# A change to a kernel

A Trainium2 kernel in raw Bass. Each change is traced through the code before it is run; then its result is given, and at the end why.

## The inputs

The reference program's inputs, by name, type and shape:

~~~text
x: float32 [1, 256, 256, 128]
L0_conv_mask: float32 [1, 256, 256]
L0_conv_ln_w: float32 [128]
L0_conv_ln_b: float32 [128]
L0_conv_w_tri: float32 [128, 4]
L0_conv_w_q: float32 [128, 128]
L0_conv_w_k: float32 [128, 128]
L0_conv_w_v: float32 [128, 128]
L0_conv_w_g: float32 [128, 128]
L0_conv_b_g: float32 [128]
L0_conv_w_o: float32 [128, 128]
L0_conv_b_o: float32 [128]
L1_conv_in_proj_w: float32 [512, 128]
L1_conv_conv_w: float32 [256, 1, 3, 3]
L1_conv_conv_b: float32 [256]
L1_conv_x_proj_w: float32 [4, 40, 256]
L1_conv_dt_projs_w: float32 [4, 256, 8]
L1_conv_dt_projs_b: float32 [4, 256]
L1_conv_A_logs: float32 [1024, 16]
L1_conv_Ds: float32 [1024]
L1_conv_ln_w: float32 [256]
L1_conv_ln_b: float32 [256]
L1_conv_out_proj_w: float32 [128, 256]
~~~

## The kernel

This version passes the check below. Parts that the changes do not touch are left out, as marked.

~~~python
from contextlib import ExitStack
import concourse.bass as bass
from concourse import mybir
P = 128
ALU = mybir.AluOpType
ACT = mybir.ActivationFunctionType
F32 = mybir.dt.float32
BF16 = mybir.dt.bfloat16
def wait(eng, sem, value):
    if not (isinstance(value, int) and value <= 0):
        eng.wait_ge(sem, value)
def turns(n, h, more=0):
    return (n - h) * 8 + 16 * more
def layer0(nc, T, N):
    HD, NH = 32, 4
    NT = N // P
# ... lines 17 to 20 left out
    with ExitStack() as ctx:
        def sb(name, shape, dt=F32):
            return ctx.enter_context(nc.sbuf_tensor(name, shape, dt))
# ... lines 24 to 34 left out
        with ExitStack() as c:
            CH, TOK = 2 * N // P, P
            xin = c.enter_context(nc.sbuf_tensor("xin", [P, 2, TOK, P], F32))
            st = c.enter_context(nc.sbuf_tensor("gst", [P, 32, CH, 6], F32))
            mvg = c.enter_context(nc.sbuf_tensor("mvg", [P, 32, 2], F32))
# ... lines 40 to 95 left out
        with ExitStack() as c:
# ... lines 97 to 100 left out
            xh = c.enter_context(nc.sbuf_tensor("xh", [P, BUFS, W2, P], F32))
            bs = c.enter_context(nc.sbuf_tensor("bs", [P, BUFS, W2, 6], F32))
            mv0 = c.enter_context(nc.sbuf_tensor("mv0", [P, BUFS, W2, 2], F32))
            sd = c.enter_context(nc.sbuf_tensor("sd", [P, BUFS, W2], F32))
# ... lines 105 to 110 left out
            pt = c.enter_context(nc.psum_tensor("pt", [P, 2, 512], F32))
# ... lines 112 to 142 left out
            with nc.Block() as block:
# ... lines 144 to 187 left out
                def _(dve):
                    dve.wait_ge(s_w, 32)
                    nc.vector.tensor_scalar(mk[:], mk[:], 1.0, 1e9, ALU.subtract, ALU.mult).then_inc(s_m, 1)
# ... lines 191 to 200 left out
                    def turn(t, h, stages):
                        m = (h - 1) % BUFS
                        if "new" in stages:
# ... lines 204 to 206 left out
                            last.then_inc(s_bn, 1)
# ... lines 208 to 210 left out
                        if "new" in stages:
                            dve.wait_ge(s_bn, t * 2 + 1)
                            nc.vector.memset(held0[:], 0.0)
                            for a in range(W2):
                                last = nc.vector.bn_aggr(mv0[:, h, a], bs[:, h, a])
                            last.then_inc(s_bn, 1)
                        if "mid" in stages:
                            dve.wait_ge(s_rc, t)
                            for a in range(W2):
                                last = nc.vector.tensor_scalar(xh[:, m, a], xh[:, m, a], mv0[:, m, a, 0:1], sd[:, m, a:a + 1],
                                                               ALU.subtract, ALU.mult)
                            last.then_inc(s_ln, 1)
                    pairs(dve, turn)
                @block.scalar
                def _(act):
                    def turn(t, h, stages):
# ... lines 227 to 229 left out
                        if "end" in stages:
                            n, e = t - 2, (h - 2) % BUFS
                            act.wait_ge(s_b, n + 1)
                            wait(act, s_st[e], dmas(n, e))
                            nc.scalar.copy(tr[:, e], pb[:, h % 2]).then_inc(s_tr, 1)
                        if "mid" in stages:
                            n, m = t - 1, (h - 1) % BUFS
                            act.wait_ge(s_t, n + 1)
                            wait(act, s_so[m], dmas(n, m))
# ... lines 239 to 241 left out
                def _(pe):
                    pe.wait_ge(s_w, 32)
                    def turn(t, h, stages):
                        if "end" in stages:
                            pe.wait_ge(s_xo, t - 1)
                            wait(pe, s_tr, t - 3)
                            pe.matmul(pb[:, h % 2], wtri[:], xo[:, (h - 2) % BUFS], start=True, stop=True).then_inc(s_b, 1)
                        if "mid" in stages:
                            m = (h - 1) % BUFS
                            pe.wait_ge(s_ln, t)
                            wait(pe, s_xo, t - 2)
                            for a in range(W2):
                                mm = pe.transpose(pt[:, m % 2, a * P:(a + 1) * P], xh[:, m, a], ident0[:])
                            mm.then_inc(s_t, 1)
                    pairs(pe, turn)
        with ExitStack() as c:
            def sc(name, shape, dt=F32):
                return c.enter_context(nc.sbuf_tensor(name, shape, dt))
            def sem(name):
                return c.enter_context(nc.semaphore(name))
# ... lines 262 to 287 left out
            banks = c.enter_context(nc.psum_tensor("banks", [P, 8, 512], F32))
# ... lines 289 to 321 left out
            with nc.Block() as block:
                @block.sync
                def _(sp):
# ... lines 325 to 329 left out
                    sp.dma_start(bg[:], T["b_g"].partition_broadcast(P)).then_inc(s_w, 16)
# ... lines 331 to 338 left out
                    def turn(r, h, stages):
                        if isinstance(r, int) and r == 0:
                            load_row(0, 0)
                        if "new" in stages and not (isinstance(r, int) and r == N - 1):
                            wait(sp, s_sc, r * NH)
# ... lines 344 to 353 left out
                def _(pe):
                    pe.wait_ge(s_w, 16 * 8)
                    pe.wait_ge(s_ini, 1)
                    def project(r, h):
                        pe.wait_ge(s_xn[h], turns(r, h, 1))
                        wait(pe, s_qe, r)
                        for k in range(2):
                            mm = pe.matmul(ps_qk[:, k * N:(k + 1) * N], wqk[:, k], xn[:, h], start=True, stop=True)
                        mm.then_inc(s_qk, 1)
                        wait(pe, s_ve, r * 2)
                        for a in range(NT):
                            mm = pe.matmul(ps_vg[:, a * 256:(a + 1) * 256], xn[:, h, a * P:(a + 1) * P],
                                           wvg[:].rearrange("p k c -> p (k c)"), start=True, stop=True)
                        mm.then_inc(s_vg, 1)
                    def turned(r, h):
                        for d in range(NH):
                            pe.wait_ge(s_ex, r * NH + (d + 1))
                            for k in range(NT):
                                for a in range(NT):
                                    mm = pe.transpose(banks[:, 2 + d, (k * NT + a) * P:(k * NT + a + 1) * P],
                                                      ss[:, h, d, a, k * P:(k + 1) * P], ident0[:])
                            mm.then_inc(s_tf, 1)
                    def sums(r, h, d):
                        if d == 0:
                            wait(pe, s_gs, r)
                            pe.wait_ge(s_ve, r * 2 + 1)
                        pe.wait_ge(s_ta if d % 2 else s_tv, r * 2 + (d // 2 + 1))
                        for k in range(NT):
                            mm = pe.matmul(ps_o[HD * d:HD * d + HD, 0:N], vv[:, h, k, HD * d:HD * d + HD], pT[:, d, k],
                                           start=(k == 0), stop=(k == NT - 1))
                        if d == NH - 1:
                            mm.then_inc(s_o, 1)
                    def scores(r, h, d):
# ... lines 387 to 389 left out
                        wait(pe, s_ta if d % 2 else s_tv, r * 2 + (d // 2 - 1))
                        for a in range(NT):
# ... lines 392 to 394 left out
                            mm = pe.matmul(dst, ones3[HD * d:HD * d + 3], mrow[HD * d:HD * d + 3, h], start=False, stop=True)
                        mm.then_inc(s_sc, 1)
                    def turn_factors(r):
                        pe.wait_ge(s_dn, r * 2 + 2)
                        wait(pe, s_xe, r - 1)
                        for a in range(NT):
                            mm = pe.transpose(ps_x[:, a * P:(a + 1) * P], den[:, a].rearrange("p h d -> p (h d)"), ident0[:])
                        mm.then_inc(s_gt, 1)
                    def output(r, h):
                        pe.wait_ge(s_gs, r + 1)
                        pe.wait_ge(s_xr[h], turns(r, h, 1))
                        pe.wait_ge(s_fc, min(r + 2, N) if isinstance(r, int) else r + 2)
                        wait(pe, s_xe, r)
                        for a in range(NT):
                            dst = ps_x[:, N + a * P:N + (a + 1) * P]
                            pe.matmul(dst, wo0[:], goT[:, h, a * P:(a + 1) * P], start=True, stop=False)
                            mm = pe.matmul(dst, xr[:, h, a], ident0[:], start=False, stop=True)
                        mm.then_inc(s_xf, 1)
# ... lines 413 to 432 left out
                def _(act):
                    def turn(r, h, stages):
                        if "new" in stages:
                            act.wait_ge(s_qk, r + 1)
                            wait(act, s_sc, r * NH - NH)
# ... lines 438 to 441 left out
                        if "mid" in stages:
                            for d in (1, 3):
                                act.wait_ge(s_tf, r * NH + (d + 1 - NH))
                                wait(act, s_o, r - 1)
                                nc.scalar.copy(pT[:, d].rearrange("p k n -> p (k n)"), banks[:, 2 + d]).then_inc(s_ta, 1)
                        for d in range(NH):
                            if "mid" in stages and d == 1:
                                act.wait_ge(s_gt, r)
                                wait(act, s_gs, r - 1)
                                nc.scalar.copy(fT[:], ps_x[:, 0:N]).then_inc(s_fc, 1)
                            if "new" in stages:
                                act.wait_ge(s_nm, r * NH + (d + 1))
                                for a in range(NT):
                                    last = nc.scalar.activation(ss[:, h, d, a], ss[:, h, d, a], ACT.Exp, bias=nmx[:, h, d, a:a + 1],
                                                                accum_out=se[:, h, a, d:d + 1])
                                last.then_inc(s_ex, 1)
                        if "end" in stages:
                            act.wait_ge(s_xf, r - 1)
                            wait(act, s_out[h], turns(r - 2, h))
                            wait(act, s_bn, r - 3)
# ... lines 462 to 466 left out
                def _(dve):
# ... lines 468 to 470 left out
                    def factors(r, h):
                        dve.wait_ge(s_ex, r * NH + NH)
                        dve.wait_ge(s_ge, r + 1)
                        wait(dve, s_gt, r)
                        nc.vector.scalar_tensor_tensor(out=den[:].rearrange("p a h d -> p (a h) d"),
                                                       in0=ge[:, h].rearrange("p a (h d) -> p (a h) d", h=NH), scalar=1.0,
                                                       in1=se[:, h].rearrange("p a h -> p (a h)").unsqueeze(2).to_broadcast([P, NT * NH, HD]),
                                                       op0=ALU.add, op1=ALU.mult).then_inc(s_dn, 1)
                        dve.wait_ge(s_dn, r * 2 + 1)
                        nc.vector.reciprocal(den[:], den[:]).then_inc(s_dn, 1)
                    def gated(r, h):
                        dve.wait_ge(s_o, r + 1)
                        dve.wait_ge(s_fc, r + 1)
                        wait(dve, s_xf, r - 1)
                        nc.vector.tensor_tensor(goT[:, h], ps_o[:, 0:N], fT[:], ALU.mult).then_inc(s_gs, 1)
                    def turn(r, h, stages):
                        if "new" in stages:
# ... lines 488 to 490 left out
                            nc.vector.tensor_tensor(ge[:, h], vg[:, :, 1], bg[:].unsqueeze(1).to_broadcast([P, NT, P]), ALU.add).then_inc(s_ve, 1)
                        if "mid" in stages:
                            for d in (0, 2):
                                dve.wait_ge(s_tf, r * NH + (d + 1 - NH))
                                wait(dve, s_o, r - 1)
                                nc.vector.tensor_copy(pT[:, d].rearrange("p k n -> p (k n)"), banks[:, 2 + d]).then_inc(s_tv, 1)
                            factors(r - 1, 1 - h)
                        if "new" in stages:
                            for d in range(NH):
                                dve.wait_ge(s_sc, r * NH + (d + 1))
                                nc.vector.memset(held1[:, NH * h + d:NH * h + d + 1], 0.0)
                                for a in range(NT):
                                    last = nc.vector.tensor_tensor_reduce(ss[:, h, d, a], banks[:, 2 + d, a * N:(a + 1) * N], tri[:, a, d],
                                                                          1.0, -3.0e38, ALU.add, ALU.max, mx[:, h, d, a:a + 1])
                                last.then_inc(s_sm, 1)
# ... lines 506 to 515 left out
                    def minus(r, h, d):
                        dve.wait_ge(s_sm, r * NH + (d + 1))
                        nc.vector.tensor_scalar(nmx[:, h, d], mx[:, h, d], -1.0, None, ALU.mult).then_inc(s_nm, 1)
# ... lines 519 to 526 left out
                    nc.vector.tensor_tensor(dv[:], dv[:], dv[:], ALU.mult).then_inc(s_f, 1)
# ... lines 528 to 532 left out
        with ExitStack() as c:
# ... lines 534 to 549 left out
            with nc.Block() as block:
                @block.sync
                def _(sp):
# ... lines 553 to 555 left out
                    def step(k, h):
                        wait(sp, s_n, k - 1)
# ... lines 558 to 569 left out
                def _(dve):
# ... lines 571 to 573 left out
                    def step(k, h):
                        dve.wait_ge(s_x[h], turns(k, h, 1))
                        wait(dve, s_o[h], turns(k, h))
                        nc.vector.tensor_scalar(xb[:, h, :, 1:N + 1], xa[:, h], gm[:], gs[:], ALU.subtract, ALU.mult).then_inc(s_n, 1)
                    chunks(dve, step)
def layer1(nc, T, H, W):
    NB_ROW = W // 32
    NB = (H // 16) * NB_ROW
    KS = (0, 2, 1, 3)
# ... lines 583 to 588 stand in the diff
        def sem(name):
            return ctx.enter_context(nc.semaphore(name))
        dA = ctx.enter_context(nc.psum_tensor("dA", [P, 2, 2, 512], F32))
        yps = ctx.enter_context(nc.psum_tensor("yps", [P, 4, 256], F32))
        cps = ctx.enter_context(nc.psum_tensor("cps", [P, 512], F32))
        misc = ctx.enter_context(nc.psum_tensor("misc", [P, 512], F32))
# ... lines 595 to 597 left out
        selc = sb("selc", [96, NST, P], BF16)
# ... lines 599 to 605 left out
        aneg = sb("aneg", [P, 4, 2, NST])
# ... lines 607 to 616 left out
        xs = sb("xs", [P, 2, 2, 512])
        xdbl = sb("xdbl", [104, 2, 512])
        part = sb("part", [96, 2, 512], BF16)
# ... lines 620 to 634 stand in the diff
        rstd = sb("rstd", [P, 4])
        held = sb("held", [P, 1])
        g = sb("g", [P, 2, 512])
# ... lines 638 to 654 stand in the diff
            s_ld2 = c2.enter_context(nc.semaphore("s_ld2"))
            s_zero = c2.enter_context(nc.semaphore("s_zero1"))
            s_v = c2.enter_context(nc.semaphore("s_v1"))
# ... lines 658 to 661 left out
            with nc.Block() as block:
                @block.sync
                def _(sp):
                    loads = [
# ... lines 666 to 678 left out
                        (selF, T["selc"]),
# ... lines 680 to 688 left out
                @block.vector
                def _(dve):
                    nc.vector.memset(dpw, 0.0).then_inc(s_zero, 1)
# ... lines 692 to 698 stand in the diff
                    for f in range(2):
                        for t in range(9):
                            last = nc.vector.tensor_scalar(tmpw[:, f * 9 + t], win[:, f], cw[:, f, t:t + 1], None, ALU.mult)
                    last.then_inc(s_scaled, 1)
                    nc.vector.tensor_copy(selc[:], selF)
# ... lines 704 to 708 left out
                    nc.vector.tensor_scalar(nident[:], ident[0:96, 0:96], -1.0, None, ALU.mult)
                    dve.wait_ge(s_v, 4)
                    for f in range(2):
                        nc.vector.tensor_scalar(dsd[:, f], ident[:], dsum[:, f:f + 1], None, ALU.mult)
# ... lines 713 to 745 left out
                def _(pe):
# ... lines 747 to 750 left out
                    srcs = [tmpw[:, t] for t in range(18)] + [win[:, 2], win[:, 3]]
                    srcs += [xpw[:, k, f * P:(f + 1) * P] for k in range(4) for f in range(2)]
# ... lines 753 to 758 left out
                        pe.transpose(misc[0:cols, 0:rows], src, ident[0:rows, 0:rows]).then_inc(s_tp, 1)
                        n += 1
        s_dec = sem("s_dec")
# ... lines 762 to 772 stand in the diff
        s_mf = sem("s_mf")
        s_me = sem("s_me")
        s_xg = sem("s_xg")
# ... lines 776 to 787 left out
        JOBS = {}
        for q in range(4):
            kind = "pre" if q == 3 else "own"
# ... lines 791 to 794 left out
            JOBS[DT1[q]] = (kind, "dt", (q + 1) % 4, 1)
        for q, u in enumerate((5, 6)):
            JOBS[u] = ("post", "unpermute", q)
        for q, u in enumerate((12, 13)):
            JOBS[u] = ("post", "turn_back", q)
        JOBS[OUT_AT] = ("post", "out", 0)
        for f, u in enumerate((21, 22)):
            JOBS[u] = ("own", "gate", f)
        TAPS = ((0, 2, 4, 6, 8, 9), (0, 1, 3, 5, 7, 8, 9))
        for f, u in enumerate((24, 29)):
            for t in range(len(TAPS[f]) - 1):
                JOBS[u + t] = ("pre", "conv", f, t)
        for q, u in enumerate((41, 42)):
# ... lines 808 to 814 stand in the diff
            return [JOBS[u] for u in sorted(JOBS) if JOBS[u][0] in kinds and fills(JOBS[u])]
        PRE = order(("pre",))
        FIRST, FULL = order(("pre", "own")), order(("pre", "own", "post"))
        LAST = order(("own", "post"))
        POST = order(("post",))
        class Phase:
            def __init__(self, kinds, jobs, b, before):
                self.kinds, self.jobs, self.b, self.before = kinds, jobs, b, before
            def misc(self, job):
                return self.before + self.jobs.index(job) + 1
            def has(self, job):
                return job is not None and job[0] in self.kinds
# ... lines 827 to 836 left out
        PRO = Phase(("pre",), PRE, -1, 0)
# ... lines 838 to 842 left out
        def row0(b):
            return b // NB_ROW * 8 if not isinstance(b, int) else (b // NB_ROW) * 8
        def col0(b):
            return b % NB_ROW * 32
        with nc.Block() as block:
            @block.sync
            def _(sp):
                def load_xg(b):
                    for s in range(2):
                        for q in range(2):
                            sp.dma_start(xg[:, s, 5 * q:5 * q + 5, :],
                                         xgp[:, bass.ds(row0(b) + (s * (H // 2) + 5 * q), 5), bass.ds(col0(b), 34)]).then_inc(s_xg, 16)
# ... lines 855 to 870 stand in the diff
                            dst = outd[0, bass.ds(row0(b) + s * (H // 2), 8), bass.ds(col0(b) + 8 * w, 8), :]
# ... lines 872 to 893 stand in the diff
                store(NB - 1)
                sp.wait_ge(s_ot, 16 * 8 * NB + 16)
            @block.tensor
            def _(pe):
                def job(ph, j, b):
                    kind, what = j[0], j[1]
                    if what == "conv" and j[3] > 0:
                        pass
                    else:
                        n = ph.misc(j if fills(j) else ("pre", "conv", j[2], len(TAPS[j[2]]) - 2)) - 1
                        if not (isinstance(n, int) and n == 0):
                            pe.wait_ge(s_me, n)
                    if what == "conv":
                        f, slot = j[2], j[3]
                        if f == 0 and slot == 0:
                            pe.wait_ge(s_xg, b * 64 + 64)
                        for t in range(TAPS[f][slot], TAPS[f][slot + 1]):
                            dy, dx = t // 3, t % 3
                            mm = pe.matmul(misc[:, :], wconv[:, f, t], xg[:, :, dy:dy + 8, dx:dx + 32],
                                           start=(t == 0), stop=(t == 8))
                        if t == 8:
                            mm.then_inc(s_mf, 1)
                    elif what == "to_pixels":
                        q = j[2]
                        pe.wait_ge(s_silu, b + 1)
                        for p in range(2):
                            for f in range(2):
                                mm = pe.transpose(misc[:, (2 * p + f) * P:(2 * p + f + 1) * P], xc[:, f, 2 * q + p], ident[:])
                        mm.then_inc(s_mf, 1)
                    elif what == "permute":
                        p = j[2]
                        for f in range(2):
                            mm = pe.matmul(misc[:, f * 256:f * 256 + 256], xcT[:, p, f * P:(f + 1) * P], pfwd[:], start=True, stop=True)
                        mm.then_inc(s_mf, 1)
                    elif what == "xproj":
                        step = j[2]
                        for f in range(2):
                            mm = pe.matmul(misc[0:104, :], wx[:, KS[step], f], xs[:, KS[step] % 2, f],
                                           start=(f == 0), stop=(f == 1))
                        mm.then_inc(s_mf, 1)
                    elif what == "dt":
                        step, f = j[2], j[3]
                        pe.matmul(misc[:, :], wdt[:, KS[step], f], xdbl[:, step % 2], start=True, stop=True).then_inc(s_mf, 1)
# ... lines 937 to 941 left out
                    elif what == "unpermute":
                        q = j[2]
                        pe.wait_ge(s_yout, b * 4 + 4)
                        for p in range(2):
                            for o in range(2):
                                mm = pe.matmul(misc[:, p * 256:p * 256 + 256], pbwd[:, o], yT[:, 2 * q + p, o * 256:o * 256 + 256],
                                               start=(o == 0), stop=(o == 1))
                        mm.then_inc(s_mf, 1)
                    elif what == "turn_back":
# ... lines 951 to 953 left out
                        for f in range(2):
                            for p in range(2):
                                mm = pe.transpose(misc[:, (2 * f + p) * P:(2 * f + p + 1) * P], yp[:, 2 * q + p, f * P:(f + 1) * P], ident[:])
                        mm.then_inc(s_mf, 1)
                    elif what == "out":
                        pe.wait_ge(s_g, b + 1)
                        pe.wait_ge(s_x1w, b + 1)
                        for p in range(4):
# ... lines 962 to 964 left out
                            mm = pe.matmul(dst, x1w[:, p * P:(p + 1) * P], ident[:], start=False, stop=True)
                        mm.then_inc(s_mf, 1)
                def spread_c(ph, u):
                    step = u // NST
                    if u % NST == 0:
                        pe.wait_ge(s_me, ph.misc(("own" if step else "pre", "split", step, 2)))
                    pe.matmul(cps[:, :], selc[:, u % NST], part[:, u // NST % 2], start=True, stop=True).then_inc(s_cb, 1)
                for u in pre_slots:
                    job(PRO, JOBS[u], 0)
                spread_c(PRO, 0)
                def body(ph):
# ... lines 976 to 992 stand in the diff
                        if u in DS_AT:
                            p = DS_AT.index(u)
                            for f in range(2):
                                pe.matmul(yps[:, p, f * P:(f + 1) * P], xs[:, 0, f, p * P:(p + 1) * P], dsd[:, f],
                                          start=False, stop=False, skip_group_check=True)
                        j = JOBS.get(u)
                        if ph.has(j):
                            job(ph, j, {"pre": b + 1, "own": b, "post": b - 1}[j[0]])
                n = phases(pe, body)
                for u in post_slots:
                    job(Phase(("post",), POST, NB, n), JOBS[u], NB - 1)
            @block.scalar
            def _(act):
                def take(ph, j, b):
# ... lines 1007 to 1014 left out
                    elif what == "gate":
                        wait(act, s_g, b)
                        nc.scalar.copy(sz[:, j[2]].rearrange("p w (r x) -> p r w x", x=8),
                                       misc[:].rearrange("p (r w x) -> p r w x", w=4, x=8)).then_inc(s_me, 1)
                    elif what == "permute":
                        p = j[2]
                        wait(act, s_dtu, b * 4)
                        nc.scalar.copy(xs[:, :, :, p * P:(p + 1) * P].rearrange("p o f l -> p f o l"),
                                       misc[:].rearrange("p (f o l) -> p f o l", f=2, o=2)).then_inc(s_me, 1)
                    elif what == "xproj":
# ... lines 1025 to 1031 stand in the diff
                            last = nc.scalar.copy(part[r:r + 32, j[2] % 2], misc[r:r + 32, :])
                        last.then_inc(s_me, 1)
                    elif what == "dt":
# ... lines 1035 to 1037 left out
                        wait(act, s_dt, n)
                        if f == 0:
                            wait(act, s_dtu, n - 1)
# ... lines 1041 to 1052 left out
                def silus(ph, conv, gate):
                    nc.scalar.preload_act_table(ACT.Silu)
                    act.wait_ge(s_me, ph.misc(("pre", "conv", 1, len(TAPS[1]) - 2) if conv else ("own", "gate", 1)))
                    if gate:
                        last = nc.scalar.activation(sz[:], sz[:], ACT.Silu)
                    if conv:
                        last = nc.scalar.activation(xc[:], xc[:], ACT.Silu)
                    last.then_inc(s_silu, 1)
# ... lines 1061 to 1070 left out
                    nc.scalar.activation(rstd[:], rstd[:], ACT.Exp, scale=-0.5).then_inc(s_rs, 1)
                def decay(v, b):
                    step, st = v // NST, v % NST
# ... lines 1074 to 1083 stand in the diff
                        last = nc.scalar.activation(out[:, f, :, lo:hi],
                                                    dtv[:, step % 2, f].rearrange("p (s l) -> p s l", l=P)[:, :, lo:hi],
                                                    ACT.Exp, scale=aneg[:, KS[step], f, st:st + 1])
                    last.then_inc(s_dec, 1)
# ... lines 1088 to 1091 left out
                def order_out(o, b):
                    act.wait_ge(s_y, b * UN + 32 * (o + 1))
                    for h in range(2):
                        nc.scalar.copy(yT[:, 2 * h:2 * h + 2, 256 * o:256 * o + 256],
                                       yps[:, 2 * h:2 * h + 2]).then_inc(s_yout, 1)
                nc.scalar.preload_act_table_set(TABLES)
                for u in pre_slots:
# ... lines 1099 to 1124 stand in the diff
                end = Phase(("post",), POST, NB, n)
                order_out(1, NB - 1)
                for u in post_slots:
                    take(end, JOBS[u], NB - 1)
                    if JOBS[u] == ("post", "unpermute", 1):
# ... lines 1130 to 1132 left out
            def _(dve):
# ... lines 1134 to 1139 left out
                        dve.wait_ge(s_ot, b * 128 + 16)
                        nc.vector.tensor_copy(outt[:], misc[:].rearrange("p (w c) -> p w c", w=4)).then_inc(s_me, 1)
                def scan(v, b):
# ... lines 1143 to 1158 stand in the diff
                    n = b * 4 + step
                    dve.wait_ge(s_soft, n * 2 + 2)
                    nc.vector.tensor_tensor(dtv[:, step % 2], vab[:], dtv[:, step % 2], ALU.add).then_inc(s_dt, 1)
                def ln_stats(ph, b):
                    dve.wait_ge(s_me, ph.misc(("post", "unpermute", 1)))
                    for p in range(4):
                        last = nc.vector.bn_stats(bst[:, p], yp[:, p])
                    last.then_inc(s_stat, 1)
                    dve.wait_ge(s_stat, b * 2 + 1)
                    nc.vector.memset(held[:], 0.0)
                    for p in range(4):
                        last = nc.vector.bn_aggr(mv[:, p], bst[:, p])
                    last.then_inc(s_stat, 1)
                def ln_apply(b):
                    dve.wait_ge(s_rs, b * 2 + 2)
                    for p in range(4):
                        last = nc.vector.tensor_scalar(yp[:, p], yp[:, p], mv[:, p, 0:1], rstd[:, p:p + 1],
                                                       ALU.subtract, ALU.mult)
                    last.then_inc(s_ln, 1)
                for u in pre_slots:
                    take(PRO, JOBS[u], 0)
                dt_of(0, 0)
                scan(0, 0)
                def body(ph):
                    b = ph.b
                    last = "pre" not in ph.kinds
                    for u in range(UN):
                        if u + 1 < UN:
# ... lines 1187 to 1193 stand in the diff
                        for q in range(4):
                            if u == DT_AT[q] and not (q == 3 and last):
                                dt_of((q + 1) % 4, b + 1 if q == 3 else b)
                        if "post" in ph.kinds and u == LN_AT:
                            ln_stats(ph, b - 1)
                        if "post" in ph.kinds and u == LN_AT + 2:
                            ln_apply(b - 1)
                n = phases(dve, body)
                end = Phase(("post",), POST, NB, n)
                ln_stats(end, NB - 1)
                ln_apply(NB - 1)
# ... lines 1205 to 1220 stand in the diff
                def gated(ph, b):
                    pool.wait_ge(s_me, ph.misc(("post", "turn_back", 1)))
                    nc.gpsimd.tensor_tensor(g[:], g[:], sz[:].rearrange("p f w c -> p f (w c)"), ALU.mult).then_inc(s_g, 1)
# ... lines 1224 to 1226 left out
                def body(ph):
                    b = ph.b
                    last = "pre" not in ph.kinds
                    for u in range(UN):
                        if u + 3 < UN:
# ... lines 1232 to 1237 stand in the diff
                                continue
                            if u == DTU_AT[q]:
                                dtu_of(*at)
                        if u == GATED_AT and "post" in ph.kinds:
                            gated(ph, b - 1)
                n = phases(pool, body)
                gated(Phase(("post",), POST, NB, n), NB - 1)
# ... lines 1245 to 1280 left out
def kernel(**inputs):
# ... lines 1282 to 1291 left out
    N = inputs["x"].shape[1]
# ... lines 1293 to 1295 left out
~~~

## The check

Each version is built for the chip and then run in the instruction-level simulator with its race detector on. The run must end, and the outputs must be finite and agree with the reference within bounds. A version can fail by a data race, a semaphore race, a deadlock, NaN or inf, wrong values, a read of memory that it has not written, or a refusal by the build. The simulator fills memory that was never written with NaN and refuses most reads of bytes that still belong to an earlier tile.

## Change 1, to the kernel above

~~~diff
--- before.py
+++ after.py
@@ -583,6 +583,17 @@
     TABLES = "natural_log_exp_and_others"
     NST = 16
     UN = 4 * NST
+    HB = 4
+    ON_POOL = (2, 6, 10, 14)
+    NP_U, ND_U = 4 * len(ON_POOL), UN - 4 * len(ON_POOL)
+    def on_pool(v):
+        return v % NST in ON_POOL
+    def pool_turn(v):
+        return sum(on_pool(w) for w in range(v))
+    def dve_turn(v):
+        return v - pool_turn(v)
+    def next_dve(v):
+        return v + 1 if not on_pool(v + 1) else v + 2
     with ExitStack() as ctx:
         def sb(name, shape, dt=F32):
             return ctx.enter_context(nc.sbuf_tensor(name, shape, dt))
@@ -620,15 +631,13 @@
         vab = sb("vab", [P, 2, 512])
         dtv = sb("dtv", [P, 2, 2, 512])
         dtu = sb("dtu", [P, 2, 2, 512])
-        bb = sb("bb", [P, 2, NST, 512])
+        bb = sb("bb", [P, 4, 4, 512])
+        cc = sb("cc", [P, 2, len(ON_POOL), 512])
         dbu = sb("dbu", [P, 4, 2, 512])
-        dA2 = sb("dA2", [P, 2, 2, 512])
         hst = sb("hst", [P, 4, 1024])
-        hc = sb("hc", [P, 2, 1024])
+        hc = sb("hc", [P, HB, 1024])
         sz = sb("sz", [P, 2, 4, P])
         yT = sb("yT", [P, 4, 512])
-        def dec(v):
-            return dA[:, v % 4] if v % 4 < 2 else dA2[:, v % 4 - 2]
         yp = xcT
         bst = sb("bst", [P, 4, 6])
         mv = sb("mv", [P, 4, 2])
@@ -638,17 +647,18 @@
         x1 = sb("x1", [P, 2, 8, 32])
         x1w = sb("x1w", [P, 512])
         outt = sb("outt", [P, 4, P])
-        bscr = nc.dram_tensor("l1_bscr", [2, NST, 512], F32, kind="Internal").ap()
+        bscr = nc.dram_tensor("l1_bscr", [2, 2 * NST, 512], F32, kind="Internal").ap()
         with ExitStack() as c2:
             def sb2(name, shape, dt=F32):
                 return c2.enter_context(nc.sbuf_tensor(name, shape, dt))
             win = xs.rearrange("p a b c -> p (a b c)")[:, 0:512].rearrange("p (t c) -> p t c", t=4)
             cw = sb2("cw", [P, 2, 9])
-            tmpw = bb[:, 0].rearrange("p a b -> p (a b)")[:, 0:18 * P].rearrange("p (t c) -> p t c", c=P)
-            xpw = bb[0:40, 1].rearrange("p a b -> p (a b)")[:, 0:1024].rearrange("p (k d) -> p k d", k=4)
+            bbf = bb.rearrange("p q a b -> p (q a b)")
+            tmpw = bbf[:, 0:18 * P].rearrange("p (t c) -> p t c", c=P)
+            xpw = bbf[0:40, 18 * P:18 * P + 1024].rearrange("p (k d) -> p k d", k=4)
             dpw = dbu.rearrange("p a b c -> p (a b c)")[:, 0:8 * 104].rearrange("p (k f r) -> p k f r", k=4, f=2)
             opw = hst.rearrange("p a b -> p (a b)")[:, 0:256]
-            selF = bb[0:96, 1].rearrange("p a b -> p (a b)")[:, 1024:1024 + NST * P].rearrange("p (k d) -> p k d", k=NST)
+            selF = bbf[0:96, 18 * P + 1024:18 * P + 1024 + NST * P].rearrange("p (k d) -> p k d", k=NST)
             dsr = sb2("dsr", [P, 4, 2])
             a4 = sb2("a4", [P, 4, 2, NST])
             s_ld = c2.enter_context(nc.semaphore("s_ld1"))
@@ -692,7 +702,6 @@
                     nc.vector.memset(wx[:], 0.0).then_inc(s_v, 1)
                     nc.vector.memset(zeros[:], 0.0)
                     nc.vector.memset(dA[:], 0.0)
-                    nc.vector.memset(dA2[:], 0.0)
                     nc.vector.memset(epsc[:], 1e-5)
                     dve.wait_ge(s_ld, 16 * 14)
                     dve.wait_ge(s_v, 1)
@@ -762,11 +771,13 @@
         s_inp = sem("s_inp")
         s_scan = sem("s_scan")
         s_hc = sem("s_hc")
+        s_hcp = sem("s_hcp")
+        s_cld = sem("s_cld")
         s_cb = sem("s_cb")
         s_y = sem("s_y")
         s_yout = sem("s_yout")
         s_bst = sem("s_bst")
-        s_bld = sem("s_bld")
+        s_bld = [sem(f"s_bld{q}") for q in range(4)]
         s_soft = sem("s_soft")
         s_dt = sem("s_dt")
         s_dtu = sem("s_dtu")
@@ -808,7 +819,7 @@
             JOBS[u] = ("pre", "to_pixels", q)
         for p, u in enumerate((43, 44, 45, 46)):
             JOBS[u] = ("pre", "permute", p)
-        DS_AT, LN_AT, GATED_AT, SILU_AT = (7, 8, 9, 10), 8, 15, 35
+        DS_AT, LN_AT, GATED_AT, SILU_AT = (7, 8, 9, 10), 8, 15, 37
         def fills(job):
             return not (job[1] == "conv" and job[3] < len(TAPS[job[2]]) - 2)
         def order(kinds):
@@ -855,16 +866,23 @@
                 def load_x1(b):
                     for s in range(2):
                         sp.dma_start(x1[:, s], x1d[:, bass.ds(row0(b) + s * (H // 2), 8), bass.ds(col0(b), 32)]).then_inc(s_x1, 16)
-                def send_b(ph, step, b):
+                def write_b(ph, step, b):
                     n = b * 4 + step
                     sp.wait_ge(s_me, ph.misc(("own" if step else "pre", "xproj", step)))
                     if not (isinstance(n, int) and n < 2):
-                        sp.wait_ge(s_bld, 16 * n - 16)
-                    sp.dma_start(bscr[step % 2], xdbl[16:32, step % 2, :]).then_inc(s_bst, 16)
+                        for slot in range(4):
+                            sp.wait_ge(s_bld[slot], 16 * n - 16)
+                        sp.wait_ge(s_cld, 16 * n - 16)
+                    sp.dma_start(bscr[step % 2], xdbl[0:32, step % 2, :]).then_inc(s_bst, 16)
                     sp.wait_ge(s_bst, n * 16 + 16)
                     if not (isinstance(n, int) and n < 2):
-                        sp.wait_ge(s_inp, n * 16 - 16)
-                    sp.dma_start(bb[:, step % 2], bscr[step % 2].partition_broadcast(P)).then_inc(s_bld, 16)
+                        sp.wait_ge(s_hcp, len(ON_POOL) * n - len(ON_POOL))
+                    sp.dma_start(cc[:, step % 2], bscr[step % 2, ON_POOL[0]:NST:ON_POOL[1] - ON_POOL[0]].partition_broadcast(P)).then_inc(s_cld, 16)
+                def load_b(q, b):
+                    step = q // 4
+                    if not (isinstance(b, int) and b * UN + 4 * q < 16):
+                        sp.wait_ge(s_inp, b * UN + (4 * q - 12))
+                    sp.dma_start(bb[:, q % 4], bscr[step % 2, NST + 4 * (q % 4):NST + 4 * (q % 4) + 4].partition_broadcast(P)).then_inc(s_bld[q % 4], 16)
                 def store(b):
                     for s in range(2):
                         for w in range(4):
@@ -872,22 +890,33 @@
                             sp.dma_start(dst, outt[64 * s:64 * s + 64, w, :]).then_inc(s_ot, 16)
                 sp.sem_inc(s_ot, 16)
                 load_xg(0)
-                send_b(PRO, 0, 0)
+                write_b(PRO, 0, 0)
+                for q in range(4):
+                    load_b(q, 0)
                 def body(ph):
                     b = ph.b
                     if "post" in ph.kinds:
                         load_x1(b - 1)
-                    send_b(ph, 1, b)
-                    send_b(ph, 2, b)
+                    write_b(ph, 1, b)
+                    for q in range(4, 8):
+                        load_b(q, b)
+                    write_b(ph, 2, b)
+                    load_b(8, b)
                     if "pre" in ph.kinds:
                         sp.wait_ge(s_mf, ph.misc(("own", "gate", 1)))
                         load_xg(b + 1)
                     if "post" in ph.kinds:
                         sp.wait_ge(s_me, ph.misc(("post", "out", 0)))
                         store(b - 1)
-                    send_b(ph, 3, b)
+                    for q in range(9, 12):
+                        load_b(q, b)
+                    write_b(ph, 3, b)
+                    for q in range(12, 16):
+                        load_b(q, b)
                     if "pre" in ph.kinds:
-                        send_b(ph, 0, b + 1)
+                        write_b(ph, 0, b + 1)
+                        for q in range(4):
+                            load_b(q, b + 1)
                 phases(sp, body)
                 load_x1(NB - 1)
                 sp.wait_ge(s_me, len(PRE) + len(FIRST) + (NB - 2) * len(FULL) + len(LAST) + len(POST))
@@ -976,17 +1005,20 @@
                     b = ph.b
                     last = "pre" not in ph.kinds
                     for u in range(UN):
-                        pe.wait_ge(s_hc, b * UN + (u + 1))
-                        if u + 1 < UN:
-                            spread_c(ph, u + 1)
-                        elif not last:
-                            spread_c(ph, 0)
+                        if on_pool(u):
+                            pe.wait_ge(s_hcp, b * NP_U + (pool_turn(u) + 1))
+                        else:
+                            pe.wait_ge(s_hc, b * ND_U + (dve_turn(u) + 1))
+                            if next_dve(u) < UN:
+                                spread_c(ph, next_dve(u))
+                            elif not last:
+                                spread_c(ph, 0)
                         first = u % 32 == 0
                         for p in range(4):
                             if first and p % 2 == 0 and (u or not (isinstance(b, int) and b == 0)):
                                 pe.wait_ge(s_yout, b * 4 + (2 if u else 0) - 1 + p // 2)
                             for f in range(2):
-                                mm = pe.matmul(yps[:, p, f * P:(f + 1) * P], hc[:, u % 2, f * 512 + p * P:f * 512 + (p + 1) * P],
+                                mm = pe.matmul(yps[:, p, f * P:(f + 1) * P], hc[:, u % HB, f * 512 + p * P:f * 512 + (p + 1) * P],
                                                ident[:], is_transpose=True, start=first and p % 2 == 0 and f == 0,
                                                stop=(u % 32 == 31), skip_group_check=True)
                         mm.then_inc(s_y, 1)
@@ -1025,7 +1057,7 @@
                         n = b * 4 + j[2]
                         wait(act, s_bst, n * 16 - 16)
                         nc.scalar.copy(xdbl[:, j[2] % 2], misc[0:104, :])
-                        wait(act, s_cb, n * NST - NST)
+                        wait(act, s_cb, n * (NST - len(ON_POOL)) - (NST - len(ON_POOL)))
                         nc.scalar.copy(part[:, j[2] % 2], misc[0:96, :]).then_inc(s_me, 1)
                     elif what == "split":
                         for r in range(32 * j[3], 96, 32):
@@ -1074,10 +1106,10 @@
                     back = KS[step] >= 2
                     if st == 0:
                         act.wait_ge(s_dt, b * 4 + step + 1)
-                    wait(act, s_scan, b * UN + (v - 3))
-                    out = dec(v).rearrange("p f (s l) -> p f s l", l=P)
+                    wait(act, s_scan, b * UN + (v - 1))
+                    out = dA[:, v % 2].rearrange("p f (s l) -> p f s l", l=P)
                     lo, hi = (0, P - 1) if back else (1, P)
-                    if st < 4:
+                    if st < 2:
                         at = P - 1 if back else 0
                         nc.scalar.copy(out[:, :, :, at], zeros[:].rearrange("p (f s) -> p f s", f=2))
                     for f in range(2):
@@ -1099,26 +1131,26 @@
                     take(PRO, JOBS[u], 0)
                     if JOBS[u] == ("pre", "conv", 1, len(TAPS[1]) - 2):
                         silus(PRO, True, False)
-                for v in range(4):
+                for v in range(2):
                     decay(v, 0)
                 def body(ph):
                     b = ph.b
                     last = "pre" not in ph.kinds
                     for u in range(UN):
+                        if u + 2 < UN:
+                            decay(u + 2, b)
+                        elif not last:
+                            decay(u + 2 - UN, b + 1)
                         if u == 0 and "post" in ph.kinds:
                             order_out(1, b - 1)
                         if u == 32:
                             order_out(0, b)
-                        if u + 4 < UN:
-                            decay(u + 4, b)
-                        elif not last:
-                            decay(u + 4 - UN, b + 1)
-                        j = JOBS.get(u)
+                        j = JOBS.get(u - 2)
                         if ph.has(j):
                             take(ph, j, {"pre": b + 1, "own": b, "post": b - 1}[j[0]])
                         if u == SILU_AT:
                             silus(ph, not last, True)
-                        if u == LN_AT + 1 and "post" in ph.kinds:
+                        if u == LN_AT + 2 and "post" in ph.kinds:
                             rstd_of(b - 1)
                             residual(b - 1)
                 n = phases(act, body)
@@ -1143,16 +1175,19 @@
                     step = v // NST
                     dve.wait_ge(s_dec, b * UN + (v + 1))
                     dve.wait_ge(s_inp, b * UN + (v + 1))
-                    wait(dve, s_hc, b * UN + (v - 3))
+                    if on_pool(v):
+                        wait(dve, s_hcp, b * NP_U + (pool_turn(v) + 1 - len(ON_POOL) // 4))
+                    else:
+                        wait(dve, s_hc, b * ND_U + (dve_turn(v) + 1 - 3))
                     way = slice(None, None, -1) if KS[step] >= 2 else slice(None)
-                    nc.vector.tensor_tensor_scan(hst[:, v % 4, way], dec(v).rearrange("p f c -> p (f c)")[:, way],
+                    nc.vector.tensor_tensor_scan(hst[:, v % 4, way], dA[:, v % 2].rearrange("p f c -> p (f c)")[:, way],
                                                  dbu[:, v % 4].rearrange("p f c -> p (f c)")[:, way],
                                                  0.0, ALU.mult, ALU.add).then_inc(s_scan, 1)
                 def times_c(v, b):
                     dve.wait_ge(s_scan, b * UN + (v + 1))
-                    dve.wait_ge(s_cb, b * UN + (v + 1))
-                    wait(dve, s_y, b * UN + (v - 1))
-                    nc.vector.tensor_tensor(hc[:, v % 2].rearrange("p (f c) -> p f c", f=2),
+                    dve.wait_ge(s_cb, b * ND_U + (dve_turn(v) + 1))
+                    wait(dve, s_y, b * UN + (v + 1 - HB))
+                    nc.vector.tensor_tensor(hc[:, v % HB].rearrange("p (f c) -> p f c", f=2),
                                             hst[:, v % 4].rearrange("p (f c) -> p f c", f=2),
                                             cps[:].unsqueeze(1).to_broadcast([P, 2, 512]), ALU.mult).then_inc(s_hc, 1)
                 def dt_of(step, b):
@@ -1187,7 +1222,8 @@
                             scan(u + 1, b)
                         elif not last:
                             scan(0, b + 1)
-                        times_c(u, b)
+                        if not on_pool(u):
+                            times_c(u, b)
                         j = JOBS.get(u - 2 if u == OUT_AT + 2 else u - 1)
                         if ph.has(j) and u != OUT_AT + 1:
                             take(ph, j, {"pre": b + 1, "own": b, "post": b - 1}[j[0]])
@@ -1205,16 +1241,24 @@
                 take(end, ("post", "out", 0), NB - 1)
             @block.gpsimd
             def _(pool):
-                def pool_wait(sem, value):
-                    pool.wait_ge(sem, value)
                 def inputs(v, b):
                     step, st = v // NST, v % NST
                     if st == 0:
                         pool.wait_ge(s_dtu, b * 4 + step + 1)
-                        pool.wait_ge(s_bld, b * 64 + (16 * step + 16))
+                    if v % 4 == 0:
+                        pool.wait_ge(s_bld[v // 4 % 4], b * 64 + (16 * step + 16))
                     wait(pool, s_scan, b * UN + (v - 3))
                     nc.gpsimd.tensor_tensor(dbu[:, v % 4], dtu[:, step % 2],
-                                            bb[:, step % 2, st].unsqueeze(1).to_broadcast([P, 2, 512]), ALU.mult).then_inc(s_inp, 1)
+                                            bb[:, v // 4 % 4, v % 4].unsqueeze(1).to_broadcast([P, 2, 512]), ALU.mult).then_inc(s_inp, 1)
+                def times_c(v, b):
+                    step, st = v // NST, v % NST
+                    pool.wait_ge(s_scan, b * UN + (v + 1))
+                    if st == ON_POOL[0]:
+                        pool.wait_ge(s_cld, b * 64 + (16 * step + 16))
+                    wait(pool, s_y, b * UN + (v + 1 - HB))
+                    nc.gpsimd.tensor_tensor(hc[:, v % HB].rearrange("p (f c) -> p f c", f=2),
+                                            hst[:, v % 4].rearrange("p (f c) -> p f c", f=2),
+                                            cc[:, step % 2, ON_POOL.index(st)].unsqueeze(1).to_broadcast([P, 2, 512]), ALU.mult).then_inc(s_hcp, 1)
                 def dtu_of(step, b):
                     pool.wait_ge(s_dt, b * 4 + (step + 1))
                     nc.gpsimd.tensor_tensor(dtu[:, step % 2], dtv[:, step % 2], xs[:, KS[step] % 2], ALU.mult).then_inc(s_dtu, 1)
@@ -1232,6 +1276,8 @@
                             inputs(u + 3, b)
                         elif not last:
                             inputs(u + 3 - UN, b + 1)
+                        if on_pool(u):
+                            times_c(u, b)
                         for q in range(4):
                             at = ((q + 1) % 4, b + 1 if q == 3 else b)
                             if q == 3 and last:
~~~

### Trace

1. Hunks in order.
- Constants: `HB = 4`, `ON_POOL = (2, 6, 10, 14)`, `NP_U` = 16, `ND_U` = 48, helper counts.
- `bb` becomes [P,4,4,512]; `cc` [P,2,4,512] is new; `dA2` and `dec` go; `hc` gets 4 slots.
- `bscr` gets 32 rows; the setup aliases move to `bbf`; the `dA2` memset goes.
- Semaphores: new `s_hcp`, `s_cld`; `s_bld` becomes four.
- `SILU_AT` 37.
- SP: `write_b`, `load_b`.
- PE: split waits, `next_dve`, `hc[:, u % HB]`.
- ACT: `s_cb` factor 12, two-slot `dA`, decay first, jobs at `u - 2`, `LN_AT + 2`.
- DVE: scan waits, `times_c` for 48 of 64.
- Pool: `times_c` for the other 16, quarter `s_bld` waits.

2. Space and aliases. Per partition `bb` falls from 64 to 32 KiB, `dA2` gives back 8, `cc` adds 16, `hc` adds 8: a net fall. In `bbf` (8192 floats), `tmpw` ends at 2304, `xpw` at 3328, `selF` at 5376: disjoint and inside. PSUM tensors are unchanged: 4+2+1+1 banks.

3. `dA` with two slots: does ACT overwrite a slot under the scan? `decay(v)` waits `s_scan` for v-1, so scan v-2, the last reader of slot v%2, is finished. Each slot is two PSUM banks, so ACT writing v and DVE reading v-1 use different banks. The zero column is written for `st < 2`, once per slot per step; forward activations write 1..127 and backward ones 0..126, so it survives the step. The PSUM page's collision warning is met by that wait. In the scan only `dA` is in PSUM; `dbu` is SBUF, so one PSUM input.

4. `hst` slots. v%4 = 2 is exactly the Pool set. Scan 6 waits `s_hcp` for 1+1-1 = 1, the product of v=2. Scan 18 waits for 4, which includes v=14. For DVE, scan 8 has `dve_turn` 6 and waits 4; v=4 is DVE product number 4 (0,1,3,4). Scan 0 of the next block waits 48(b+1)-2, and v=60 is number 46 of the block. All exact.

5. `hc` slots. `times_c(v)` waits `s_y` for v-3, so transpose v-4 of the same slot has completed. PE waits `s_hcp` for `pool_turn(u)+1` or `s_hc` for `dve_turn(u)+1`: u=2 gives 1, u=3 gives hc 3 (0,1,3), u=63 gives 48. The operands of the Pool product are `hst`, `cc`, `hc`, all SBUF, which GpSimd may touch.

6. `cps`. At a DVE u the hc wait covers the reader of the present `cps`, then PE spreads `next_dve(u)`: 1 goes to 3, 13 to 15, 15 to 16, 63 to 64, hence `spread_c(ph, 0)`. No DVE index is skipped, and DVE waits `s_cb` for `dve_turn(v)+1`. `part` is refilled after 12n-12 spreads, all those of steps up to n-2. Exact.

7. `bb` quarters. `load_b(q)` waits `s_inp` for 4q-12: q=4 waits 4 (inputs 0..3), q=15 waits 48, and q=0 of the next block waits 64(b+1)-12, inputs 0..51, the readers of its quarter. Inputs wait `s_bld[v//4%4]` for 16 per step. Those inputs consumed the earlier load on that semaphore, so two loads of one quarter are never in flight together, the hazard the Trainium skill names on its DMA page.

8. `bscr`. `write_b(n)` waits all four `s_bld` and `s_cld` at 16n-16, so the reads of step n-2 are finished before its buffer is rewritten. The readback waits `s_bst` at 16n+16. `ON_POOL[0]:NST:4` gives rows 2, 6, 10, 14, four rows into `cc`'s four. `NST + 4*(q%4)` gives rows 16..31, formerly `xdbl[16:32]`, the B rows. That rows 0..15 hold C in selc order rests on setup lines left out.

9. `s_cld`: can load n join load n-1 in flight? `write_b(n)` asks `s_cld` 16n-16 and `s_hcp` 4n-4, neither of which covers load n-1. A further order may come from `s_me` for xproj n. If PE runs that job at slot u with u%16 ≥ 2 in step n-1, it has first waited `s_hcp` for that step's first Pool product, which waited load n-1; the chain PE, `s_mf`, ACT, `s_me`, SP then orders it. With the slot at the first two units of a step this chain would be missing. The slots are among lines left out. Printed neighbours fit later ones: permutes end at 46, and unpermutes sit at 5 and 6. This stays a residual risk, not a finding.

10. ACT moved later: do the cycles close? At ACT u, `decay(u+2)` needs scan u, issued at DVE u-1. Job u-2 needs PE to have done transpose u-2, which needs product u-2 and no later decay. A PE job at u waiting for job u-1 needs ACT u+1, thus scan u+1, which DVE issues at u before `times_c(u)`. It needs inputs u+1, issued at Pool u-2. No cycle.

11. Fixed points. `ln_stats` at DVE 8 waits unpermute 6; if ACT takes it, that is ACT 8 after `decay(10)`, which needs scan 8, and DVE already issued scan 9. `rstd_of` at ACT 10 needs scan 10; DVE at 10 has issued scan 11 before `ln_apply` waits. The last conv slot is 34, taken at ACT 36, and `silus` at 37 follows; `to_pixels` at PE 41 waits for it. `gated` at Pool 15 waits turn_back 13; an ACT take at 15 needs scan 15, with inputs 18 already issued. Decay(16) at ACT 14 waits `s_dt`; jobs to slot 11 were taken by then, the same job bound as before (decay 16 at u=12 preceded job 12).

12. `DT_AT`: a dt job of slot s is now taken after scan s+2, so DVE must reach `dt_of` at s+1 or later. `DT_AT` and `DT1` are left out and unchanged. The old schedule admitted `DT_AT` = s, so this is a second place that unseen numbers could break. Jobs at 62 or 63 would be missed by ACT; the dt jobs cannot be there, because decay 64 at ACT 62 already needs them.

13. SP order. `load_b(8)` supplies inputs 32..35, so Pool reaches u=32 without `load_b(9)`. Before that load SP waits only gate 22 and the out job, whose placement must lie before that point; `write_b(2)` needs xproj 2. `order_out` after `decay(34)` needs scan 32, issued at DVE 31, while PE is held at u=32: no cycle. `order_out` at u=0 follows `decay(2)`, needing scan 0, issued at DVE 63 of the block before.

14. Weighing: every printed count resolves exactly, and no failure follows from a visible line. The riskiest new access is Pool's read of `hst` slot 2 against the next scan, closed by `wait(dve, s_hcp, ...)` with `pool_turn(v)`. The remaining doubts are the `s_cld` overlap and the dt slots. The forecast is a pass.

Verdict before the run: it passes the check (chance of passing: 77 in 100).

### Result

The version passed the check.

## Why change 1 passed

A near version failed with a semaphore race:

~~~text
SemaphoreRace: Pool (I-9328) waits for semaphore $190 s_bld >= 16, which can be met by SP (I-3259) (incremented it to 16) and also by SP (I-3262) (incremented it to 64): on hardware the wait may pass after either.
~~~

From that version to this one:

~~~diff
--- before.py
+++ after.py
@@ -778,5 +778,5 @@
         s_yout = sem("s_yout")
         s_bst = sem("s_bst")
-        s_bld = sem("s_bld")
+        s_bld = [sem(f"s_bld{q}") for q in range(4)]
         s_soft = sem("s_soft")
         s_dt = sem("s_dt")
@@ -871,5 +871,6 @@
                     sp.wait_ge(s_me, ph.misc(("own" if step else "pre", "xproj", step)))
                     if not (isinstance(n, int) and n < 2):
-                        sp.wait_ge(s_bld, 64 * n - 64)
+                        for slot in range(4):
+                            sp.wait_ge(s_bld[slot], 16 * n - 16)
                         sp.wait_ge(s_cld, 16 * n - 16)
                     sp.dma_start(bscr[step % 2], xdbl[0:32, step % 2, :]).then_inc(s_bst, 16)
@@ -882,5 +883,5 @@
                     if not (isinstance(b, int) and b * UN + 4 * q < 16):
                         sp.wait_ge(s_inp, b * UN + (4 * q - 12))
-                    sp.dma_start(bb[:, q % 4], bscr[step % 2, NST + 4 * (q % 4):NST + 4 * (q % 4) + 4].partition_broadcast(P)).then_inc(s_bld, 16)
+                    sp.dma_start(bb[:, q % 4], bscr[step % 2, NST + 4 * (q % 4):NST + 4 * (q % 4) + 4].partition_broadcast(P)).then_inc(s_bld[q % 4], 16)
                 def store(b):
                     for s in range(2):
@@ -1246,5 +1247,5 @@
                         pool.wait_ge(s_dtu, b * 4 + step + 1)
                     if v % 4 == 0:
-                        pool.wait_ge(s_bld, b * 256 + (4 * v + 16))
+                        pool.wait_ge(s_bld[v // 4 % 4], b * 64 + (16 * step + 16))
                     wait(pool, s_scan, b * UN + (v - 3))
                     nc.gpsimd.tensor_tensor(dbu[:, v % 4], dtu[:, step % 2],
~~~

It could most easily have broken at the first four `load_b` calls. For `b*UN + 4*q < 16` the `s_inp` wait is skipped, so SP issues four loads with nothing between them.

The near version put all four on one `s_bld`. Its message shows the result: Pool's wait for 16 can be met by I-3259, which brings the count to 16, or by I-3262, which brings it to 64. These are likely the first and fourth load.

The rule is in the message. The Trainium skill's DMA page gives the hardware ground: a DMA's engines post their +1s independently, so a later load's increments can fill an earlier load's 16.

This version has `s_bld[q % 4]`, and Pool waits `s_bld[v // 4 % 4]` for `b * 64 + (16 * step + 16)`. The next load of a quarter waits `s_inp` for 4q-12, for example 4 at q = 4. That covers inputs 0..3, and input 0 had waited for the quarter's first load. So each semaphore has one load in flight.

The `write_b` wait changes with it, from `64 * n - 64` on one counter to `16 * n - 16` on each of four. Both mean n-1 steps' loads.

The trace in hindsight. The forecast was right. Step 7 decided it: it applies the one-load-in-flight rule to each quarter's semaphore and shows the order through `s_inp`.

Steps 9 and 12 left doubts on hidden job slots: two `s_cld` loads overlapping, and a dt job taken after `dt_of` needs it. The pass settles both for the checker, not for a chip; the passing version shows neither as a fault. Step 8 rests on left-out setup lines for the C rows, and step 13 on the placement of xproj 2 and the out job.

To carry over. When one DMA load is split into several issued back to back, check that each load in flight that is waited for by itself has its own semaphore, and that the next load on that semaphore is ordered after the wait for the earlier load or after the earlier load's increments.
